# Transformer decoder block with self-attention, cross-attention and top-2 routed experts

A Trainium2 kernel in raw Bass, and a series of changes to it. Each change is traced through the code, then its result is given.

The kernel runs 16 self-attention steps, then 16 cross-attention steps, then expert tiles and a final layer norm, with one hand-written instruction stream per engine. In `step`, a front `f` is projected and split into bf16 parts while the back `b`, usually `f - 1`, goes through scores, softmax and output projection. The tensor engine reuses the PSUM regions `M0` and `M1` for projections and transposes, `S` for scores and `O` for weighted values. The scalar and vector engines empty those regions into SBUF buffers such as `vaug`, `qkn` and `nmaxT`, and transfers on the sync queue bring in `xin` and `xnat`. Semaphores, most of them wrapped in `Signal` and `Paired`, order everything: `after` gives the count to wait for and `begun` skips waits on steps that do not exist.

## The inputs

The reference program's inputs, by name, type and shape:

~~~text
x: float32 [16, 256, 256]
ctx_1024: float32 [16, 256, 256]
L0_attn_Wk: float32 [256, 256]
L0_attn_Wq: float32 [256, 256]
L0_attn_Wv: float32 [256, 256]
L0_attn_Wo: float32 [256, 256]
L0_attn_bo: float32 [256]
L0_attn_kln_g: float32 [16]
L0_attn_kln_b: float32 [16]
L0_attn_qln_g: float32 [16]
L0_attn_qln_b: float32 [16]
L0_xattn_Wq: float32 [256, 256]
L0_xattn_bq: float32 [256]
L0_xattn_Wk: float32 [256, 256]
L0_xattn_bk: float32 [256]
L0_xattn_Wv: float32 [256, 256]
L0_xattn_bv: float32 [256]
L0_xattn_Wo: float32 [256, 256]
L0_xattn_bo: float32 [256]
L0_ffn_router_w: float32 [8, 256]
L0_ffn_w1: float32 [8, 512, 256]
L0_ffn_b1: float32 [8, 512]
L0_ffn_w2: float32 [8, 256, 512]
L0_ffn_b2: float32 [8, 256]
~~~

## The kernel

This version passes the check below. Parts that the changes do not touch are left out, as marked.

~~~python
from contextlib import ExitStack
import numpy as np
import concourse.bass as bass
from concourse import mybir
F32 = mybir.dt.float32
BF16 = mybir.dt.bfloat16
I32 = mybir.dt.int32
U32 = mybir.dt.uint32
ALU = mybir.AluOpType
ACT = mybir.ActivationFunctionType
AX = mybir.AxisListType
P = 128
B, T, E, H = 16, 256, 256, 16
D = E // H
NT = T // P
KC = E // P
N = B * T
NE, F, TOPK = 8, 512, 2
FC = F // P
EPS = 1e-5
GRP = 4
NG = H // GRP
NU = NG * NT
SLOTS = ((0, 0), (0, 1), (1, 0), (1, 1), (0, 2), (2, 0))
ROWS = len(SLOTS) * D
MASKED = -1e30
MAGIC = 0x5F3759DF - 2 ** 31
REGION = N + P
PADS = NE * REGION
ROW = 272
COL_CW, COL_ID = E, E + NE
TILES = (TOPK * N + NE * (P - 1)) // P + 1
TILES += TILES % 2
N_CST = 18
N_READY = 12
LNB = 4
class Signal:
    def __init__(self, sem, n, first=0):
        self.sem, self.n, self.first = sem, n, first
    def after(self, b, k=None):
        return (b - self.first) * self.n + (self.n if k is None else k)
    def begun(self, b, k=None):
        v = self.after(b, k)
        return not isinstance(v, int) or v > 0
    def counter(self, b):
        k = [0]
        def count():
            k[0] += 1
            return self.after(b, k[0])
        return count
class Paired:
    def __init__(self, sems, n):
        self.sems, self.n = sems, n
    def after(self, b, p):
        return (b - p) * (self.n // 2) + self.n
# ... lines 56 to 68 left out
def decoder_block(nc, x, xT, ctxT, wqk_self, wv_self, wo_self, wq_x, wk_x, wv_x, wo_x, bo_self, bo_x,
                  gains, shifts, bq_x, bk_x, bv_x, rope, router, w1, b1, w2, b2, consts, tables, out):
    x1_dram = nc.dram_tensor("x1_dram", (N, E), F32, kind="Internal").ap()
    acc_dram = nc.dram_tensor("acc_dram", (N + P, E), F32, kind="Internal").ap()
    xs_dram = nc.dram_tensor("xs_dram", (PADS + P, ROW), F32, kind="Internal").ap()
    part_dram = nc.dram_tensor("part_dram", (2, 3, 2, E, T), BF16, kind="Internal").ap()
    with ExitStack() as ctx:
        def sb(name, shape, dt=F32):
            return ctx.enter_context(nc.sbuf_tensor(name, shape, dt))
        def sem(name):
            return ctx.enter_context(nc.semaphore(name))
        def signal(name, n, first=0):
            return Signal(sem(name), n, first)
        def paired(name, n):
            return Paired([sem(f"{name}_{p}") for p in range(2)], n)
        def apart(eng):
            eng.sem_inc(passed, 1)
# ... lines 86 to 165 left out
        PS = ctx.enter_context(nc.psum_tensor("PS", [P, 4096], F32))
        S = [PS[:, 0:1024], PS[:, 1024:2048]]
        O = PS[:, 2048:3072]
# ... lines 169 to 232 left out
        def groups16(ap):
            return ap[:].rearrange("p t (h d) -> p (t h) d", d=D)
        def bc(ap, n):
            return ap.unsqueeze(len(ap.shape)).to_broadcast(list(ap.shape) + [n])
        def heads4(ap):
            return ap[:].rearrange("p t (q h d) -> p (t q) h d", q=2, d=D)
        def per_head(table):
            a = table.rearrange("p t q d -> p (t q) d").unsqueeze(2)
            return a.to_broadcast([P, NT * 2, H, table.shape[3]])
        def keys_of(cross, t):
            return T if cross else (t + 1) * P
        def queries_of(cross, kt):
            return 0 if cross else kt * P
        TURN_AT = 5
        def routes_last(b, cross):
            return cross and not (isinstance(b, int) and b == B)
        def over(step, in_loop_pairs):
            step(0, False, None, False, 0)
            step(1, False, 0, False, 1)
            step(2, False, 1, False, 0)
            with in_loop_pairs(1, B // 2 - 1) as j:
                step(2 * j + 1, False, 2 * j, False, 1)
                step(2 * j + 2, False, 2 * j + 1, False, 0)
            step(B - 1, False, B - 2, False, 1)
            step(B, True, B - 1, False, 0)
            step(B + 1, True, B, True, 1)
            step(B + 2, True, B + 1, True, 0)
            with in_loop_pairs(B // 2 + 1, B - 1) as j:
                step(2 * j + 1, True, 2 * j, True, 1)
                step(2 * j + 2, True, 2 * j + 1, True, 0)
            step(2 * B - 1, True, 2 * B - 2, True, 1)
            step(None, True, 2 * B - 1, True, 0)
        def over_tiles(step, loop):
            step(0, None, 0)
            step(1, 0, 1)
            step(2, 1, 0)
            with loop(1, TILES // 2 - 1) as i:
                step(2 * i + 1, 2 * i, 1)
                step(2 * i + 2, 2 * i + 1, 0)
            step(TILES - 1, TILES - 2, 1)
            step(None, TILES - 1, 0)
        def over_ln(step, loop):
            step(0, 0)
            step(1, 1)
            with loop(1, N // P // LNB // 2) as i:
                step(2 * i, 0)
                step(2 * i + 1, 1)
        def expert_of(eng, j):
            return eng.value_load(tbli[0:1, 0, bass.ds(j, 1)], min_val=0, max_val=NE - 1)
        block = ctx.enter_context(nc.Block())
        @block.sync
        def _(sp):
            def load(b, cross, p):
                if v_pe.begun(b - 2):
                    sp.wait_ge(v_pe.sem, v_pe.after(b - 2))
                if qk_pe.begun(b - 2):
                    sp.wait_ge(qk_pe.sem, qk_pe.after(b - 2))
                src = (ctxT if cross else xT).rearrange("(c p) n -> p c n", p=P)
                s = b - B if cross else b
                apart(sp)
                sp.dma_start(xin[:, p], src[:, :, bass.ds(s * T, T)]).then_inc(xin_in.sems[p], 16)
                if xb_ready.begun(b - 2):
                    sp.wait_ge(xb_ready.sem, xb_ready.after(b - 2))
# ... lines 296 to 301 left out
                apart(sp)
                sp.dma_start(xnat[:, p], nat[:, bass.ds(s * NT, NT), :]).then_inc(xnat_in.sems[p], 16)
            n = 0
            for dst, src in ((cst, consts), (small, tables), (w_qk, wqk_self), (w_v, wv_self)):
# ... lines 306 to 314 left out
            assert n == N_CST
            def step(f, f_cross, b, b_cross, fp):
                last = isinstance(f, int) and f == 2 * B - 1
                if f is not None and not last:
                    nxt_cross = f_cross or (isinstance(f, int) and f == B - 1)
                    load(f + 1, nxt_cross, 1 - fp)
                if b is not None:
                    sp.wait_ge(maxT_ready.sem, maxT_ready.after(b))
                    sp.dma_start(qst[ROWS:ROWS + 1, 1 - fp], nmaxT[:]).then_inc(max_in.sem, 16)
                if f is not None:
# ... lines 325 to 359 left out
            def tile(f, b, fp):
                if f is None:
                    return
                apart(sp)
                first = sp.value_load(tbli[0:1, 1, bass.ds(f, 1)], min_val=0, max_val=PADS)
                if meta_ready.begun(f - 2):
                    sp.wait_ge(meta_ready.sem, meta_ready.after(f - 2))
                apart(sp)
                if xsT_pe.begun(f - 2):
                    sp.wait_ge(xsT_pe.sem, xsT_pe.after(f - 2))
                apart(sp)
                sp.dma_start(rows[:, fp, :], xs_dram[bass.ds(first, P), :]).then_inc(rows_in.sems[fp], 16)
            over_tiles(tile, sp.Fori)
            sp.wait_ge(added.sem, added.after(TILES - 1))
# ... lines 374 to 376 left out
            def load_ln(g, p):
                sp.dma_start(lnx[:, p], acc[bass.ds(g, 1)].rearrange("o p n e -> (o p) n e")
                             ).then_inc(ln_in.sems[p], 16)
            def store_ln(g, p):
                sp.wait_ge(ln_ready.sem, ln_ready.after(g))
                apart(sp)
                sp.dma_start(res[bass.ds(g, 1)].rearrange("o p n e -> (o p) n e"), lnx[:, p]
                             ).then_inc(ln_out.sem, 16)
# ... lines 385 to 396 left out
        def _(pe):
            pe.wait_ge(cst_in, 16 * N_CST)
            pe.wait_ge(cst_ready, N_READY)
            def turn_x1(f, fp):
                pe.wait_ge(xnat_in.sems[fp], xnat_in.after(f, fp))
                if onT_ready.begun(f - 2):
                    pe.wait_ge(onT_ready.sem, onT_ready.after(f - 2))
                if x1T_ready.begun(f - 1):
                    pe.wait_ge(x1T_ready.sem, x1T_ready.after(f - 1))
                for t in range(NT):
                    for c in range(KC):
                        o = (c * NT + t) * P
                        ins = pe.transpose(M0[:, o:o + P], xnat[:, fp, t, c * P:(c + 1) * P], ident[:])
                ins.then_inc(x1T_pe.sem, 1)
            def project_v(f, cross, fp):
                pe.wait_ge(xin_in.sems[fp], xin_in.after(f, fp))
                if hi_ready.begun(f - 1):
                    pe.wait_ge(hi_ready.sem, hi_ready.after(f - 1))
                if rest_ready.begun(f - 1):
                    pe.wait_ge(rest_ready.sem, rest_ready.after(f - 1))
                if y_link.begun(f - 2, 1):
                    pe.wait_ge(y_link.sem, y_link.after(f - 2, 1))
                w = wx_v if cross else w_v
                for t in range(NT):
                    for c in range(KC):
                        ins = pe.matmul(M1[:, t * E:(t + 1) * E], xin[:, fp, c, t * P:(t + 1) * P],
                                        w[:, c, :], start=(c == 0), stop=(c == KC - 1))
                ins.then_inc(v_pe.sem, 1)
            def project_qk(f, cross, fp, t):
                if t:
                    pe.wait_ge(qk_ready.sem, qk_ready.after(f, t))
                else:
                    if onT_ready.begun(f - 2):
                        pe.wait_ge(onT_ready.sem, onT_ready.after(f - 2))
                if cross:
                    pe.wait_ge(x1T_ready.sem, x1T_ready.after(f))
                    for w, a, o in ((wx_q, x1T[:], 0), (wx_k, xin[:, fp], E)):
                        for c in range(KC):
                            ins = pe.matmul(M0[:, o:o + E], a[:, c, t * P:(t + 1) * P], w[:, c, :],
                                            start=(c == 0), stop=(c == KC - 1))
                else:
                    for c in range(KC):
                        ins = pe.matmul(M0, xin[:, fp, c, t * P:(t + 1) * P], w_qk[:, c, :],
                                        start=(c == 0), stop=(c == KC - 1))
                ins.then_inc(qk_pe.sem, 1)
            def scores(b, cross, bp, u):
                t, g = divmod(u, NG)
                nk = keys_of(cross, t)
                if u == 0:
                    pe.wait_ge(stack_in.sem, stack_in.after(b))
                if u >= 2:
                    pe.wait_ge(max_ready.sem, max_ready.after(b, u - 1))
                else:
                    if exp_ready.begun(b - 1):
                        pe.wait_ge(exp_ready.sem, exp_ready.after(b - 1))
                for i in range(GRP):
                    h = GRP * g + i
                    o = S[u % 2][:, i * nk:(i + 1) * nk]
                    q = qst[0:ROWS, bp, h, t * P:(t + 1) * P]
                    if cross:
                        ins = pe.matmul(o, q, kst[0:ROWS, bp, h, 0:nk], start=True, stop=True)
                        continue
                    if t:
                        pe.matmul(o[:, 0:t * P], q, kst[0:ROWS, bp, h, 0:t * P], start=True, stop=True)
                    pe.matmul(o[:, t * P:nk], q, kst[0:ROWS, bp, h, t * P:nk], start=True, stop=False)
                    ins = pe.matmul(o[:, t * P:nk], identb[:], maskb[:], start=False, stop=True)
                ins.then_inc(scores_pe.sem, 1)
            def turn_max(b, has_front, f):
                pe.wait_ge(max_ready.sem, max_ready.after(b))
                if has_front:
                    pe.wait_ge(v_ready.sem, v_ready.after(f))
                else:
                    if y_link.begun(b - 1, 1):
                        pe.wait_ge(y_link.sem, y_link.after(b - 1, 1))
                if max_in.begun(b - 1):
                    pe.wait_ge(max_in.sem, max_in.after(b - 1))
                for t in range(NT):
                    ins = pe.transpose(M1[0:H, t * P:(t + 1) * P], nmax[:, t, :], ident[:])
                ins.then_inc(maxT_pe.sem, 1)
            def scores_T(b, cross, bp, u):
                g, kt = divmod(u, NT)
                q0 = queries_of(cross, kt)
                nq = T - q0
                if u == 0:
                    pe.wait_ge(max_in.sem, max_in.after(b))
                if u >= 2:
                    pe.wait_ge(exp_ready.sem, exp_ready.after(b, u - 1))
                for i in range(GRP):
                    h = GRP * g + i
                    ins = pe.matmul(S[u % 2][:, i * nq:(i + 1) * nq],
                                    kst[:, bp, h, kt * P:(kt + 1) * P], qst[:, bp, h, q0:T],
                                    start=True, stop=True)
                ins.then_inc(scoresT_pe.sem, 1)
            def weigh(b, cross, bp, u):
# ... lines 491 to 498 left out
                if cross:
                    pe.wait_ge(exp_ready.sem, exp_ready.after(b, u + 1))
                else:
                    pe.wait_ge(masked.sem, masked.after(b, u + 1))
                parts = ((0, T),) if cross else ((0, P), (P, T)) if kt == 0 else ((P, T),)
                for lo, hi in parts:
                    whole = not cross and hi == P
                    for i in range(GRP):
                        ins = pe.matmul(O[32 * i:32 * i + 32, g * T + lo:g * T + hi],
                                        vaug[:, bp, kt, GRP * g + i, :], pT[:, u % 3, i, lo - q0:hi - q0],
                                        start=(kt == 0), stop=(kt == NT - 1 or whole))
                ins.then_inc(pv_pe.sem, 1)
            def turn_qk(f, cross, b, has_back, t):
                if cross:
                    pe.wait_ge(rope_link.sem, rope_link.after(f))
                else:
                    pe.wait_ge(gain_link.sem, gain_link.after(f))
                M = (M0, M1)[t]
                if has_back and routes_last(b, cross):
                    if t == 0 and x2T_ready.begun(b - 1):
                        pe.wait_ge(x2T_ready.sem, x2T_ready.after(b - 1))
                    if t == 1 and rank_ready.begun(b - 1):
                        pe.wait_ge(rank_ready.sem, rank_ready.after(b - 1))
                if t == 0:
                    pe.wait_ge(qk_ready.sem, qk_ready.after(f))
                elif has_back:
                    pe.wait_ge(maxT_ready.sem, maxT_ready.after(b))
                else:
                    pe.wait_ge(v_ready.sem, v_ready.after(f))
                for j in range(4):
                    ins = pe.transpose(M[:, j * P:(j + 1) * P], qkn[:, t, j * P:(j + 1) * P], ident[:])
                ins.then_inc(turned.sem, 1)
            def turn_o(b, f, has_front):
                for t in range(NT):
                    M = (M0, M1)[t]
                    if has_front:
                        pe.wait_ge(rest_ready.sem, rest_ready.after(f, t + 1))
                        pe.wait_ge(hi_ready.sem, hi_ready.after(f, t + 1))
                    elif t == 0:
                        if x2T_ready.begun(b - 1):
                            pe.wait_ge(x2T_ready.sem, x2T_ready.after(b - 1))
                    else:
                        pe.wait_ge(maxT_ready.sem, maxT_ready.after(b))
                        pe.wait_ge(rank_ready.sem, rank_ready.after(b - 1))
                    if t == 0:
# ... lines 544 to 548 left out
            def project_o(b, cross):
                pe.wait_ge(on_ready.sem, on_ready.after(b))
                for t in range(NT):
                    for c in range(KC):
                        o = (c * NT + t) * P
                        ins = pe.transpose(M0[:, o:o + P], on[:, t, c * P:(c + 1) * P], ident[:])
                ins.then_inc(onT_pe.sem, 1)
                pe.wait_ge(onT_ready.sem, onT_ready.after(b))
                w = wx_o if cross else w_o
                for t in range(NT):
                    for c in range(KC):
                        ins = pe.matmul(M1[:, t * E:(t + 1) * E], onT[:, c, t * P:(t + 1) * P],
                                        w[:, c, :], start=(c == 0), stop=(c == KC - 1))
                ins.then_inc(wo_pe.sem, 1)
            def turn_x2(b, f):
                pe.wait_ge(xo_ready.sem, xo_ready.after(b))
                if logits_pe.begun(b - 1):
                    pe.wait_ge(logits_pe.sem, logits_pe.after(b - 1))
                if f is not None:
                    pe.wait_ge(qk_ready.sem, qk_ready.after(f))
                pe.wait_ge(onT_ready.sem, onT_ready.after(b))
                for t in range(NT):
                    for c in range(KC):
                        o = (c * NT + t) * P
                        ins = pe.transpose(M0[:, o:o + P], pay[:, t, c * P:(c + 1) * P], ident[:])
                ins.then_inc(x2T_pe.sem, 1)
            def rate(b, last_max):
                pe.wait_ge(x2T_ready.sem, x2T_ready.after(b))
                if last_max:
                    pe.wait_ge(maxT_ready.sem, maxT_ready.after(b + 1))
                pe.wait_ge(y_link.sem, y_link.after(b, 1))
                for t in range(NT):
                    for c in range(KC):
                        ins = pe.matmul(M1[:, t * NE:(t + 1) * NE], x2T[:, c, t * P:(t + 1) * P],
                                        rw[:, c, :], start=(c == 0), stop=(c == KC - 1))
                ins.then_inc(logits_pe.sem, 1)
            def count_tokens(b):
                pe.wait_ge(hot_ready.sem, hot_ready.after(b))
                o = 2 * NE
                pe.matmul(M1[:, o:o + NE], trib[:], ohb[:, 0, :], start=True, stop=True)
                pe.matmul(M1[:, o + NE:o + 2 * NE], onesb[:], ohb[:, 0, :], start=True, stop=False)
                pe.matmul(M1[:, o + NE:o + 2 * NE], trib[:], ohb[:, 1, :], start=False, stop=True)
                pe.matmul(M1[:, o + 2 * NE:o + 3 * NE], onesb[:], ohb[:, 0, :], start=True, stop=False)
                pe.matmul(M1[:, o + 2 * NE:o + 3 * NE], onesb[:], ohb[:, 1, :], start=False, stop=True
                          ).then_inc(rank_pe.sem, 1)
            def step(f, f_cross, b, b_cross, fp):
                front, back = f is not None, b is not None
                bp = 1 - fp
                if front:
                    if f_cross:
                        turn_x1(f, fp)
                    project_v(f, f_cross, fp)
                    project_qk(f, f_cross, fp, 0)
                if back:
                    for u in range(NU // 2):
                        scores(b, b_cross, bp, u)
                if front:
                    project_qk(f, f_cross, fp, 1)
                if back:
                    for u in range(NU // 2, NU):
                        scores(b, b_cross, bp, u)
                    turn_max(b, front, f)
                    scores_T(b, b_cross, bp, 0)
                    for u in range(1, NU):
                        scores_T(b, b_cross, bp, u)
                        weigh(b, b_cross, bp, u - 1)
                        if routes_last(b, b_cross):
                            if u == 1:
                                turn_x2(b - 1, f)
                            elif u == 2:
                                rate(b - 1, True)
                            elif u == TURN_AT:
                                count_tokens(b - 1)
                        if front and u == TURN_AT:
                            turn_qk(f, f_cross, b, back, 0)
                            turn_qk(f, f_cross, b, back, 1)
                elif front:
                    turn_qk(f, f_cross, b, back, 0)
                    turn_qk(f, f_cross, b, back, 1)
                if back:
                    weigh(b, b_cross, bp, NU - 1)
                    turn_o(b, f, front)
                    project_o(b, b_cross)
                if not front:
                    turn_x2(b, None)
                    rate(b, False)
                    count_tokens(b)
            over(step, pe.Fori)
            pe.wait_ge(table_ready, 3)
            pe.wait_ge(moe_in, 32)
            def bank(n, p):
                return PS[:, (2 * n + p) * 512:(2 * n + p + 1) * 512]
            def tile(f, b, fp):
                bp = 1 - fp
                if f is not None:
                    pe.wait_ge(rows_in.sems[fp], rows_in.after(f, fp))
                    if xsT_ready.begun(f - 2):
                        pe.wait_ge(xsT_ready.sem, xsT_ready.after(f - 2))
# ... lines 647 to 649 left out
                    ins.then_inc(xsT_pe.sem, 1)
                if b is not None:
                    pe.wait_ge(hact_ready.sem, hact_ready.after(b))
                    if hT_ready.begun(b - 2):
# ... lines 654 to 657 left out
                    ins.then_inc(hT_pe.sem, 1)
                if f is not None:
                    e = expert_of(pe, f)
                    pe.wait_ge(xsT_ready.sem, xsT_ready.after(f))
# ... lines 662 to 667 left out
                    ins.then_inc(h_pe.sem, 1)
                if b is not None:
                    e = expert_of(pe, b)
                    pe.wait_ge(hT_ready.sem, hT_ready.after(b))
# ... lines 672 to 680 left out
        def _(act):
            act.wait_ge(cst_ready, N_READY)
            def copy_x2T(b):
                act.wait_ge(x2T_pe.sem, x2T_pe.after(b))
                act.activation(x2T[:].rearrange("p c t -> p (c t)"), M0, ACT.Copy
                               ).then_inc(x2T_ready.sem, 1)
            def exp_gap(b):
                act.wait_ge(gap_ready.sem, gap_ready.after(b))
                act.activation(pe1[:, 1, :], pe1[:, 0, :], ACT.Exp).then_inc(e_ready.sem, 1)
            def step(f, f_cross, b, b_cross, fp):
                front, back = f is not None, b is not None
                bp = 1 - fp
                if front and f_cross:
                    act.wait_ge(x1T_pe.sem, x1T_pe.after(f))
                    if qk_pe.begun(f - 1):
                        act.wait_ge(qk_pe.sem, qk_pe.after(f - 1))
                    act.activation(x1T[:].rearrange("p c t -> p (c t)"), M0, ACT.Copy
                                   ).then_inc(x1T_ready.sem, 1)
                if front and not f_cross:
                    act.wait_ge(v_pe.sem, v_pe.after(f))
                    if pv_pe.begun(f - 2):
                        act.wait_ge(pv_pe.sem, pv_pe.after(f - 2))
                    act.activation(vaug[:, fp, :, :, 0:D], M1.rearrange("p (t h d) -> p t h d", t=NT, d=D),
                                   ACT.Copy).then_inc(v_ready.sem, 1)
                    if turned.begun(f - 1):
                        act.wait_ge(turned.sem, turned.after(f - 1))
                    for t in range(NT):
                        act.wait_ge(qk_pe.sem, qk_pe.after(f, t + 1))
                        act.activation(qkn[:, t, :], M0, ACT.Copy).then_inc(qk_ready.sem, 1)
                if back:
                    act.wait_ge(maxT_pe.sem, maxT_pe.after(b))
                    act.activation(nmaxT[:], M1[0:H, 0:T], ACT.Copy).then_inc(maxT_ready.sem, 1)
                def weights(u):
                    kt = u % NT
                    nq = T - queries_of(b_cross, kt)
                    act.wait_ge(scoresT_pe.sem, scoresT_pe.after(b, u + 1))
                    if u >= 3:
                        act.wait_ge(pv_pe.sem, pv_pe.after(b, u - 2))
                    else:
                        if pv_pe.begun(b - 1):
                            act.wait_ge(pv_pe.sem, pv_pe.after(b - 1))
                    act.activation(pT[:, u % 3, :, 0:nq],
                                   S[u % 2][:, 0:GRP * nq].rearrange("p (h q) -> p h q", h=GRP),
                                   ACT.Exp).then_inc(exp_ready.sem, 1)
                if back:
                    for u in range(2):
                        weights(u)
                if front and not f_cross:
                    act.wait_ge(centered.sem, centered.after(f))
                    act.activation(sq[:], xc[:], ACT.Square).then_inc(squared.sem, 1)
                if back:
                    if routes_last(b, b_cross):
                        copy_x2T(b - 1)
                    for u in range(2, TURN_AT):
                        weights(u)
                    if routes_last(b, b_cross):
                        exp_gap(b - 1)
                if front:
                    if parts_out.begun(f - 1):
                        act.wait_ge(parts_out.sem, parts_out.after(f - 1))
                    for t in range(NT):
                        act.wait_ge(turned.sem, turned.after(f, t + 1))
                        act.activation(th[:, 0, :, t * P:(t + 1) * P],
                                       (M0, M1)[t].rearrange("p (j q) -> p j q", j=4), ACT.Copy
                                       ).then_inc(hi_ready.sem, 1)
                if back:
                    for u in range(TURN_AT, NU):
                        weights(u)
                if back:
                    act.wait_ge(pv_pe.sem, pv_pe.after(b))
                    if o_pe.begun(b - 1):
                        act.wait_ge(o_pe.sem, o_pe.after(b - 1))
                    act.activation(oT[:, 2:4, :], O[:, 512:1024].rearrange("p (g t) -> p g t", g=2),
                                   ACT.Copy).then_inc(oT_b.sem, 1)
                    act.wait_ge(onT_pe.sem, onT_pe.after(b))
                    if wo_pe.begun(b - 1):
# ... lines 757 to 778 left out
        def _(dve):
# ... lines 780 to 795 left out
            dve.wait_ge(cst_ready, N_READY)
            def copy_v(f, fp):
                dve.wait_ge(v_pe.sem, v_pe.after(f))
                if pv_pe.begun(f - 2):
                    dve.wait_ge(pv_pe.sem, pv_pe.after(f - 2))
                src = M1.rearrange("p (t h d) -> p t h d", t=NT, d=D)
                bias = bv[:].rearrange("p (h d) -> p h d", d=D)
                for t in range(NT):
                    ins = dve.tensor_tensor(vaug[:, fp, t, :, 0:D], src[:, t], bias, ALU.add)
                ins.then_inc(v_ready.sem, 1)
            def copy_qk(f, t):
                dve.wait_ge(qk_pe.sem, qk_pe.after(f, t + 1))
                if turned.begun(f - 1):
                    dve.wait_ge(turned.sem, turned.after(f - 1))
                dve.tensor_tensor(qkn[:, t, :], M0, bqk[:].rearrange("p q e -> p (q e)"), ALU.add
                                  ).then_inc(qk_ready.sem, 1)
            def maxima(b, cross, u):
                t, g = divmod(u, NG)
                nk = keys_of(cross, t)
                dve.wait_ge(scores_pe.sem, scores_pe.after(b, u + 1))
                if u == 0:
                    if maxT_pe.begun(b - 1):
                        dve.wait_ge(maxT_pe.sem, maxT_pe.after(b - 1))
                dve.tensor_reduce(nmax[:, t, g * GRP:(g + 1) * GRP],
                                  S[u % 2][:, 0:GRP * nk].rearrange("p (h k) -> p h k", h=GRP),
                                  AX.X, ALU.max, negate=True).then_inc(max_ready.sem, 1)
            def head_norms(f):
                count = norm_link.counter(f)
                dve.wait_ge(qk_ready.sem, qk_ready.after(f))
                gs, hv, v, yy, t0, t1 = (st[:, i, :] for i in range(6))
                dve.tensor_reduce(gs, groups16(qkn), AX.X, ALU.add).then_inc(norm_link.sem, 1)
                dve.wait_ge(norm_link.sem, count())
                if squared.begun(f - 1):
                    dve.wait_ge(squared.sem, squared.after(f - 1))
                dve.scalar_tensor_tensor(out=groups16(xc), in0=bc(gs, D), scalar=-1.0 / D,
                                         in1=groups16(qkn), op0=ALU.mult, op1=ALU.add
                                         ).then_inc(centered.sem, 1)
                dve.wait_ge(squared.sem, squared.after(f))
                dve.tensor_reduce(gs, groups16(sq), AX.X, ALU.add).then_inc(norm_link.sem, 1)
                dve.wait_ge(norm_link.sem, count())
                dve.tensor_scalar(hv, gs, 0.5 / D, 0.5 * EPS, ALU.mult, ALU.add).then_inc(norm_link.sem, 1)
                dve.wait_ge(norm_link.sem, count())
                dve.tensor_scalar(v, gs, 1.0 / D, EPS, ALU.mult, ALU.add).then_inc(norm_link.sem, 1)
                dve.wait_ge(norm_link.sem, count())
                rsqrt_steps(dve, norm_link.sem, count, v, hv, yy, t0, t1)
                dve.tensor_tensor(groups16(qkn), groups16(xc), bc(yy, D), ALU.mult).then_inc(norm_link.sem, 1)
                dve.wait_ge(norm_link.sem, count())
            def rotate(f):
                count = rope_link.counter(f)
                dve.wait_ge(qk_ready.sem, qk_ready.after(f))
                x4, s4 = heads4(qkn), heads4(sq)
                h = D // 2
                dve.tensor_tensor(s4[:, :, :, 0:h], x4[:, :, :, h:D], per_head(cs[:, 1, :, :, 0:h]),
                                  ALU.mult).then_inc(rope_link.sem, 1)
                dve.wait_ge(rope_link.sem, count())
                dve.tensor_tensor(s4[:, :, :, h:D], x4[:, :, :, 0:h], per_head(cs[:, 1, :, :, h:D]),
                                  ALU.mult).then_inc(rope_link.sem, 1)
                dve.wait_ge(rope_link.sem, count())
                dve.wait_ge(cosined.sem, cosined.after(f))
                dve.tensor_tensor(qkn[:], xc[:], sq[:], ALU.add).then_inc(rope_link.sem, 1)
                dve.wait_ge(rope_link.sem, count())
            def finish(b, cross, bp):
# ... lines 858 to 860 left out
                dve.tensor_tensor(y[:], M1.rearrange("p (t e) -> p t e", t=NT), xb[:, bp], ALU.add
                                  ).then_inc(y_link.sem, 1)
                dve.wait_ge(y_link.sem, count())
                for t in range(NT):
                    dve.bn_stats(bst[:, t, :], y[:, t, :]).then_inc(y_link.sem, 1)
                    dve.wait_ge(y_link.sem, count())
                for t in range(NT):
                    apart(dve)
                    dve.bn_aggr(mv[:, t, :], bst[:, t, :]).then_inc(y_link.sem, 1)
                    dve.wait_ge(y_link.sem, count())
                v, hv, yy, t0, t1 = (ls[:, i, 0:NT] for i in range(5))
                dve.tensor_scalar(v, mv[:, 0:NT, 1], EPS, None, ALU.add).then_inc(y_link.sem, 1)
                dve.wait_ge(y_link.sem, count())
                dve.tensor_scalar(hv, mv[:, 0:NT, 1], 0.5, 0.5 * EPS, ALU.mult, ALU.add).then_inc(y_link.sem, 1)
                dve.wait_ge(y_link.sem, count())
                rsqrt_steps(dve, y_link.sem, count, v, hv, yy, t0, t1)
                if cross:
# ... lines 878 to 890 left out
            def choose(b):
# ... lines 892 to 936 left out
                c2 = carry[:].unsqueeze(1).to_broadcast([P, NT, NE])
                dve.tensor_tensor(rank[:], M1[:, 2 * NE:4 * NE].rearrange("p (t e) -> p t e", t=NT),
                                  c2, ALU.add).then_inc(router_link.sem, 1)
                dve.wait_ge(router_link.sem, count())
                dve.tensor_tensor(carry[:], M1[:, 4 * NE:5 * NE], carry[:], ALU.add
                                  ).then_inc(rank_ready.sem, 1)
                for t in range(NT):
                    r2 = rank[:, t, :].unsqueeze(1).to_broadcast([P, TOPK, NE])
                    dve.tensor_tensor(sel[:, t], oh[:, t], r2, ALU.mult).then_inc(router_link.sem, 1)
                    dve.wait_ge(router_link.sem, count())
                dve.tensor_reduce(posf[:], sel[:].rearrange("p t k e -> p (t k) e"), AX.X, ALU.add
                                  ).then_inc(router_link.sem, 1)
                dve.wait_ge(router_link.sem, count())
                dve.tensor_copy(posi[:], posf[:]).then_inc(row_ready.sem, 1)
            def step(f, f_cross, b, b_cross, fp):
                front, back = f is not None, b is not None
                bp = 1 - fp
                if front and f_cross:
                    copy_v(f, fp)
                    copy_qk(f, 0)
                if back:
                    for u in range(NU // 2):
                        maxima(b, b_cross, u)
                if front and f_cross:
                    copy_qk(f, 1)
                if back:
                    for u in range(NU // 2, NU):
                        maxima(b, b_cross, u)
                if front:
                    if f_cross:
                        rotate(f)
                    else:
                        head_norms(f)
                        count = gain_link.counter(f)
                        for a in range(2):
                            dve.tensor_tensor(heads4(qkn), heads4(qkn), per_head(gb[:, a]), (ALU.mult, ALU.add)[a]
                                              ).then_inc(gain_link.sem, 1)
                            dve.wait_ge(gain_link.sem, count())
                if back and routes_last(b, b_cross):
                    choose(b - 1)
                if front:
                    for t in range(NT):
                        dve.wait_ge(turned.sem, turned.after(f, t + 1))
                        dve.wait_ge(hi_ready.sem, hi_ready.after(f, t + 1))
                        if lo_ready.begun(f - 1, t + 1):
                            dve.wait_ge(lo_ready.sem, lo_ready.after(f - 1, t + 1))
                        dve.tensor_tensor(rr[:, t], (M0, M1)[t].rearrange("p (j q) -> p j q", j=4),
                                          th[:, 0, :, t * P:(t + 1) * P], ALU.subtract
                                          ).then_inc(rest_ready.sem, 1)
                        dve.wait_ge(rest_ready.sem, rest_ready.after(f, t + 1))
                        dve.tensor_copy(th[:, 1, :, t * P:(t + 1) * P], rr[:, t]).then_inc(mid_ready.sem, 1)
                        dve.wait_ge(mid_ready.sem, mid_ready.after(f, t + 1))
                        dve.tensor_tensor(th[:, 2, :, t * P:(t + 1) * P], rr[:, t],
                                          th[:, 1, :, t * P:(t + 1) * P], ALU.subtract
                                          ).then_inc(lo_ready.sem, 1)
                if back:
                    dve.wait_ge(pv_pe.sem, pv_pe.after(b))
                    if o_pe.begun(b - 1):
                        dve.wait_ge(o_pe.sem, o_pe.after(b - 1))
# ... lines 996 to 1043 left out
            def every_j(ap):
                return ap.unsqueeze(1).to_broadcast([P, TILES, NE])
# ... lines 1046 to 1071 left out
            def tile(f, b, fp):
                bp = 1 - fp
                if f is not None:
                    dve.wait_ge(rows_in.sems[fp], rows_in.after(f, fp))
                    dve.tensor_copy(meta[:, fp], rows[:, fp, COL_CW:COL_ID + 1]).then_inc(meta_ready.sem, 1)
                if b is not None:
# ... lines 1078 to 1106 left out
            def norm(g, p):
                count = ln_link.counter(g)
                dve.wait_ge(ln_in.sems[p], ln_in.after(g, p))
                for n in range(LNB):
                    dve.bn_stats(bst[:, n, :], lnx[:, p, n, :]).then_inc(ln_link.sem, 1)
# ... lines 1112 to 1129 left out
        def _(pool):
# ... lines 1131 to 1134 left out
            def scatter(b):
                pool.wait_ge(row_ready.sem, row_ready.after(b))
                pool.wait_ge(router_link.sem, router_link.after(b))
                apart(pool)
                for t in range(NT):
                    for k in range(TOPK):
                        c = t * TOPK + k
                        pool.indirect_dma_start(
                            out=xs_dram, out_offset=bass.IndirectOffsetOnAxis(ap=posi[:, c:c + 1], axis=0),
                            in_=pay[:, t, :], in_offset=None).then_inc(scattered.sem, 16)
            def step(f, f_cross, b, b_cross, fp):
                front, back = f is not None, b is not None
                if front:
                    pool.wait_ge(xnat_in.sems[fp], xnat_in.after(f, fp))
                    if y_link.begun(f - 2):
                        pool.wait_ge(y_link.sem, y_link.after(f - 2))
                    for t in range(NT):
                        ins = pool.tensor_tensor(xb[:, fp, t, :], xnat[:, fp, t, :],
# ... lines 1153 to 1160 left out
                def mask(u):
                    pool.wait_ge(exp_ready.sem, exp_ready.after(b, u + 1))
                    apart(pool)
                    d = pT[:, u % 3, :, 0:P]
                    pool.affine_select(d, d, [[0, GRP], [1, P]], ALU.is_ge, 0.0, base=0,
                                       channel_multiplier=-1).then_inc(masked.sem, 1)
# ... lines 1167 to 1182 left out
            def tile(f, b, fp):
                if b is None:
                    return
                pool.wait_ge(ye_link.sem, ye_link.after(b))
                if added.begun(b - 1):
                    pool.wait_ge(added.sem, added.after(b - 1))
                apart(pool)
                pool.indirect_dma_start(
                    out=acc_dram, out_offset=bass.IndirectOffsetOnAxis(ap=rowid[:, 1 - fp, 0:1], axis=0),
                    in_=ye[:, 1 - fp], in_offset=None, compute_op=ALU.add).then_inc(added.sem, 16)
# ... lines 1193 to 1212 left out
def kernel(**inputs):
# ... lines 1214 to 1216 left out
    def rows_of(w):
        return w.reshape(-1, P, w.shape[1]).transpose(1, 0, 2)
    def spread(v):
        return np.broadcast_to(v, (P,) + v.shape)
    def qk(q, k):
        return np.broadcast_to(np.stack([q, k]), (P, NT, 2, D))
# ... lines 1223 to 1252 left out
    args = [nc.dram_tensor(k, v.shape, mybir.dt.from_np(v.dtype), kind="ExternalInput").ap()
            for k, v in arrays.items()]
    args.append(nc.dram_tensor("result", (N, E), F32, kind="ExternalOutput").ap())
# ... lines 1256 to 1259 left out
~~~

## The check

Each version is built for the chip and then run in the instruction-level simulator with its race detector on. The run must end, and the outputs must be finite and agree with the reference within bounds. A version can fail by a data race (a PSUM bank conflict among them), a semaphore race, a deadlock, NaN or inf, wrong values, a read of memory that it has not written, or a refusal by the build. The simulator fills memory that was never written with NaN and refuses most reads of bytes that still belong to an earlier tile.

## Change 1, to the kernel above

~~~diff
--- before.py
+++ after.py
@@ -952,7 +952,6 @@
                 front, back = f is not None, b is not None
                 bp = 1 - fp
                 if front and f_cross:
-                    copy_v(f, fp)
                     copy_qk(f, 0)
                 if back:
                     for u in range(NU // 2):
@@ -964,6 +963,7 @@
                         maxima(b, b_cross, u)
                 if front:
                     if f_cross:
+                        copy_v(f, fp)
                         rotate(f)
                     else:
                         head_norms(f)
~~~

For cross fronts, the call to `copy_v(f, fp)` on the vector engine moves from before `copy_qk(f, 0)` to just before `rotate(f)`, after all the `maxima` calls. Two things are to be checked: whether `M1` holds the output of `project_v` until the later `copy_v` has read it, and whether every wait ahead of `copy_v` is met without tensor-engine work that itself waits for `v_ready`.

`project_v` writes `M1` and signals `v_pe`. The calls after it on the tensor engine, `project_qk` and `scores`, write `M0` and `S`; the next writer of `M1` is `turn_max`. `over` gives every cross front a back, so `turn_max` runs `pe.wait_ge(v_ready.sem, v_ready.after(f))`. `copy_v` puts its increment on the second of its two reads, and VectorE's queue is strict FIFO (the Trainium skill, "PSUM — Partial Sum Buffer"). `M1` is therefore kept until both reads are done.

Ahead of `copy_v` now stand `copy_qk(f, 0)`, `copy_qk(f, 1)` and `NU` = 8 `maxima`. They need both `project_qk` calls and eight `scores`, all queued before `turn_max`, plus `turned` of `f - 1` and `maxT_pe` of `b - 1` from the previous step. In return, `scores` for `u >= 2` needs from this step of the vector engine only `maxima(u - 2)`, and `project_qk` at `t = 1` only `copy_qk(f, 0)`; both sit ahead of `copy_v`. Its own waits are `v_pe` of `f`, signalled early in the step, and `pv_pe` of `f - 2`, from the previous step. No wait leads back to `v_ready`.

Verdict: it passes the check.

Result: the version passed the check.

## Change 2, on top of change 1

~~~diff
--- before.py
+++ after.py
@@ -408,14 +408,9 @@
                         o = (c * NT + t) * P
                         ins = pe.transpose(M0[:, o:o + P], xnat[:, fp, t, c * P:(c + 1) * P], ident[:])
                 ins.then_inc(x1T_pe.sem, 1)
-            def project_v(f, cross, fp):
-                pe.wait_ge(xin_in.sems[fp], xin_in.after(f, fp))
-                if hi_ready.begun(f - 1):
-                    pe.wait_ge(hi_ready.sem, hi_ready.after(f - 1))
-                if rest_ready.begun(f - 1):
-                    pe.wait_ge(rest_ready.sem, rest_ready.after(f - 1))
-                if y_link.begun(f - 2, 1):
-                    pe.wait_ge(y_link.sem, y_link.after(f - 2, 1))
+            def project_v(f, cross, fp, b):
+                if b is not None:
+                    pe.wait_ge(maxT_ready.sem, maxT_ready.after(b))
                 w = wx_v if cross else w_v
                 for t in range(NT):
                     for c in range(KC):
@@ -426,6 +421,11 @@
                 if t:
                     pe.wait_ge(qk_ready.sem, qk_ready.after(f, t))
                 else:
+                    pe.wait_ge(xin_in.sems[fp], xin_in.after(f, fp))
+                    if hi_ready.begun(f - 1):
+                        pe.wait_ge(hi_ready.sem, hi_ready.after(f - 1))
+                    if rest_ready.begun(f - 1):
+                        pe.wait_ge(rest_ready.sem, rest_ready.after(f - 1))
                     if onT_ready.begun(f - 2):
                         pe.wait_ge(onT_ready.sem, onT_ready.after(f - 2))
                 if cross:
@@ -461,13 +461,10 @@
                     pe.matmul(o[:, t * P:nk], q, kst[0:ROWS, bp, h, t * P:nk], start=True, stop=False)
                     ins = pe.matmul(o[:, t * P:nk], identb[:], maskb[:], start=False, stop=True)
                 ins.then_inc(scores_pe.sem, 1)
-            def turn_max(b, has_front, f):
+            def turn_max(b):
                 pe.wait_ge(max_ready.sem, max_ready.after(b))
-                if has_front:
-                    pe.wait_ge(v_ready.sem, v_ready.after(f))
-                else:
-                    if y_link.begun(b - 1, 1):
-                        pe.wait_ge(y_link.sem, y_link.after(b - 1, 1))
+                if y_link.begun(b - 1, 1):
+                    pe.wait_ge(y_link.sem, y_link.after(b - 1, 1))
                 if max_in.begun(b - 1):
                     pe.wait_ge(max_in.sem, max_in.after(b - 1))
                 for t in range(NT):
@@ -521,8 +518,6 @@
                         pe.wait_ge(rank_ready.sem, rank_ready.after(b - 1))
                 if t == 0:
                     pe.wait_ge(qk_ready.sem, qk_ready.after(f))
-                elif has_back:
-                    pe.wait_ge(maxT_ready.sem, maxT_ready.after(b))
                 else:
                     pe.wait_ge(v_ready.sem, v_ready.after(f))
                 for j in range(4):
@@ -572,8 +567,10 @@
                         o = (c * NT + t) * P
                         ins = pe.transpose(M0[:, o:o + P], pay[:, t, c * P:(c + 1) * P], ident[:])
                 ins.then_inc(x2T_pe.sem, 1)
-            def rate(b, last_max):
+            def rate(b, f, last_max):
                 pe.wait_ge(x2T_ready.sem, x2T_ready.after(b))
+                if f is not None:
+                    pe.wait_ge(v_ready.sem, v_ready.after(f))
                 if last_max:
                     pe.wait_ge(maxT_ready.sem, maxT_ready.after(b + 1))
                 pe.wait_ge(y_link.sem, y_link.after(b, 1))
@@ -597,7 +594,6 @@
                 if front:
                     if f_cross:
                         turn_x1(f, fp)
-                    project_v(f, f_cross, fp)
                     project_qk(f, f_cross, fp, 0)
                 if back:
                     for u in range(NU // 2):
@@ -607,7 +603,10 @@
                 if back:
                     for u in range(NU // 2, NU):
                         scores(b, b_cross, bp, u)
-                    turn_max(b, front, f)
+                    turn_max(b)
+                if front:
+                    project_v(f, f_cross, fp, b)
+                if back:
                     scores_T(b, b_cross, bp, 0)
                     for u in range(1, NU):
                         scores_T(b, b_cross, bp, u)
@@ -616,7 +615,7 @@
                             if u == 1:
                                 turn_x2(b - 1, f)
                             elif u == 2:
-                                rate(b - 1, True)
+                                rate(b - 1, f, True)
                             elif u == TURN_AT:
                                 count_tokens(b - 1)
                         if front and u == TURN_AT:
@@ -631,7 +630,7 @@
                     project_o(b, b_cross)
                 if not front:
                     turn_x2(b, None)
-                    rate(b, False)
+                    rate(b, None, False)
                     count_tokens(b)
             over(step, pe.Fori)
             pe.wait_ge(table_ready, 3)
@@ -697,11 +696,6 @@
                     act.activation(x1T[:].rearrange("p c t -> p (c t)"), M0, ACT.Copy
                                    ).then_inc(x1T_ready.sem, 1)
                 if front and not f_cross:
-                    act.wait_ge(v_pe.sem, v_pe.after(f))
-                    if pv_pe.begun(f - 2):
-                        act.wait_ge(pv_pe.sem, pv_pe.after(f - 2))
-                    act.activation(vaug[:, fp, :, :, 0:D], M1.rearrange("p (t h d) -> p t h d", t=NT, d=D),
-                                   ACT.Copy).then_inc(v_ready.sem, 1)
                     if turned.begun(f - 1):
                         act.wait_ge(turned.sem, turned.after(f - 1))
                     for t in range(NT):
@@ -723,8 +717,15 @@
                                    S[u % 2][:, 0:GRP * nq].rearrange("p (h q) -> p h q", h=GRP),
                                    ACT.Exp).then_inc(exp_ready.sem, 1)
                 if back:
-                    for u in range(2):
-                        weights(u)
+                    weights(0)
+                if front and not f_cross:
+                    act.wait_ge(v_pe.sem, v_pe.after(f))
+                    if pv_pe.begun(f - 2):
+                        act.wait_ge(pv_pe.sem, pv_pe.after(f - 2))
+                    act.activation(vaug[:, fp, :, :, 0:D], M1.rearrange("p (t h d) -> p t h d", t=NT, d=D),
+                                   ACT.Copy).then_inc(v_ready.sem, 1)
+                if back:
+                    weights(1)
                 if front and not f_cross:
                     act.wait_ge(centered.sem, centered.after(f))
                     act.activation(sq[:], xc[:], ACT.Square).then_inc(squared.sem, 1)
~~~

`project_v` moves behind `turn_max`, its `xin_in`, `hi_ready` and `rest_ready` waits go to `project_qk` at `t == 0`, and the scalar engine's `vaug` copy moves between `weights(0)` and `weights(1)`. Two things are to be checked: whether each writer of `M1` follows the last read of its earlier contents, and whether the `maxT_ready`, `v_pe` and `v_ready` waits form no cycle across engines.

In a full step `M1` is written by `turn_max`, `project_v`, `rate` and `count_tokens` when `routes_last`, `turn_qk` at `t = 1`, `turn_o` and `project_o`. `turn_max` waits for `y_link.after(b - 1, 1)`, the read of the last `project_o`; `turn_qk` data of front 0 is covered by `hi_ready` and `rest_ready` at 2 in `project_qk`. `project_v` waits for `maxT_ready.after(b)`, set by the copy into `nmaxT`. `rate` and `turn_qk` wait for `v_ready.after(f)`, `turn_qk` also for `rank_ready`, and `turn_o` for the second `hi_ready` and `rest_ready`. `count_tokens` writes other columns of `M1` behind `rate`, and `project_o` keeps its wait for `on_ready`. Each writer follows the last read.

The `nmaxT` copy needs `maxT_pe`, which `turn_max` gives before `project_v`. `weights(0)` needs `scores_T(0)`, which waits for `max_in`, sent after `maxT_ready`. The `vaug` copy then needs only `v_pe` of `f` and the earlier `pv_pe`. `turn_qk` asks for `v_ready` behind `scores_T(5)`, which needs `weights(3)`; no `weights` call waits for `v_ready`. For cross fronts `copy_v` follows eight `maxima`, whose `scores` all precede `turn_max`. There is no cycle.

Verdict: it passes the check.

Result: the version passed the check.

## Change 3, to the kernel above

~~~diff
--- before.py
+++ after.py
@@ -723,8 +723,15 @@
                                    S[u % 2][:, 0:GRP * nq].rearrange("p (h q) -> p h q", h=GRP),
                                    ACT.Exp).then_inc(exp_ready.sem, 1)
                 if back:
-                    for u in range(2):
-                        weights(u)
+                    weights(0)
+                if front and not f_cross:
+                    act.wait_ge(v_pe.sem, v_pe.after(f))
+                    if pv_pe.begun(f - 2):
+                        act.wait_ge(pv_pe.sem, pv_pe.after(f - 2))
+                    act.activation(vaug[:, fp, :, :, 0:D], M1.rearrange("p (t h d) -> p t h d", t=NT, d=D),
+                                   ACT.Copy).then_inc(v_ready.sem, 1)
+                if back:
+                    weights(1)
                 if front and not f_cross:
                     act.wait_ge(centered.sem, centered.after(f))
                     act.activation(sq[:], xc[:], ACT.Square).then_inc(squared.sem, 1)
~~~

For self-attention fronts, the scalar engine gains a second copy of `M1` into `vaug`, with its own `v_ready` increment, between `weights(0)` and `weights(1)`; the earlier copy stays. Two things are to be checked: whether `M1` holds the output of `project_v` for `f` whenever a copy into `vaug` reads it, and whether the increments of `v_ready` per step match what `v_ready.after(f)` counts.

For `f >= 1` the first copy reads `M1` while it holds the output of `project_v`. `turn_max` then transposes `nmax` into `M1[0:H, t * P:(t + 1) * P]`, which is partitions 0 to 15 and columns 0 to 255. The scalar engine copies that into `nmaxT` after `maxT_pe`, runs `weights(0)`, and only then reaches the added copy. Its wait for `v_pe.after(f)` was met long before. It reads all of `M1`, and columns 0 to 255 are `t = 0`, all 16 heads of 16 values. The values of tokens 0 to 15 in `vaug[:, fp, 0]` are thus overwritten with negated score maxima of sequence `f - 1`, and `weigh` uses them in the next step.

`v_ready` now rises by 2 per self front while `after(f)` counts 1, so `turn_max` for front 1 finds its 2 already there. That surplus is masked: `turn_max` stands behind `project_qk` at `t = 1`, which waits for a `qk_ready` issued after the first copy on a strict FIFO queue (the Trainium skill, "PSUM — Partial Sum Buffer"). The overwritten values make the attention output wrong for sequences 1 to 15.

Verdict: it gives wrong values.

Result: the version gave wrong values.

~~~text
output 0 (16, 256, 256): relative error 2.571e-01 (under 2e-2 is asked for); farthest at (15, 0, 5): 0.08298025280237198 for 3.2635538578033447
~~~
